# A change to a kernel

A Trainium2 kernel in raw Bass. Each change is traced through the code before it is run; then its result is given, and at the end why.

## The inputs

From the reference program:

~~~python
kernel_name = 'mk_flamingo_gated_d4_seqx_r4_a23e6f'
~~~

The reference program's inputs, by name, type and shape:

~~~text
x: float32 [8, 256, 256]
ctx_1024: float32 [8, 256, 256]
mask_BxS2_bf1: bool [8, 256]
g_xattn: float32 [4]
g_ffn: float32 [4]
L0_ffn_w_gate: float32 [704, 256]
L0_ffn_w_up: float32 [704, 256]
L0_ffn_w_down: float32 [256, 704]
L1_xattn_Wq: float32 [256, 1024]
L1_xattn_Wk: float32 [256, 1024]
L1_xattn_Wv: float32 [256, 1024]
L1_xattn_Wo: float32 [1024, 256]
L1_xattn_bo: float32 [256]
L1_ffn_gate_W: float32 [8, 256]
L1_ffn_w1_e: float32 [8, 256, 1024]
L1_ffn_w3_e: float32 [8, 256, 1024]
L1_ffn_w2_e: float32 [8, 1024, 256]
L1_ffn_w1_s: float32 [8, 256, 128]
L1_ffn_w3_s: float32 [8, 256, 128]
L1_ffn_w2_s: float32 [8, 128, 256]
L2_xattn_W_out: float32 [256, 256]
L2_xattn_b_out: float32 [256]
L2_ffn_w_gate: float32 [768, 256]
L2_ffn_w_up: float32 [768, 256]
L2_ffn_w_down: float32 [256, 768]
L3_ffn_w_gate: float32 [1024, 256]
L3_ffn_w_up: float32 [1024, 256]
L3_ffn_w_down: float32 [256, 1024]
~~~

## The kernel

This version passes the check below. Parts that the changes do not touch are left out, as marked.

~~~python
from contextlib import ExitStack
import concourse.bass as bass
from concourse import mybir
P = 128
F32 = mybir.dt.float32
F32R = mybir.dt.float32r
BF16 = mybir.dt.bfloat16
U32 = mybir.dt.uint32
I32 = mybir.dt.int32
U8 = mybir.dt.uint8
ALU = mybir.AluOpType
ACT = mybir.ActivationFunctionType
AX = mybir.AxisListType
B, S, D = 8, 256, 256
# ... lines 15 to 22 left out
        self.sem, self.per = sem, per
# ... lines 24 to 36 left out
    def sem(self, name):
        return self.ctx.enter_context(self.nc.semaphore(name))
# ... lines 39 to 61 left out
    def sem(self, name):
        self.sems.append(self.nc.alloc_semaphore(f"{self.name}_{name}"))
        return self.sems[-1]
# ... lines 65 to 78 left out
def schedule(eng, n, steps):
    most = max(lag for lag, _ in steps)
    def turn(u, par):
        for lag, step in steps:
            if not isinstance(u, int) or 0 <= u - lag < n:
                step(u - lag, (par - lag) % 2)
    first = most + 2 + most % 2
    for u in range(first):
        turn(u, u % 2)
    with eng.Fori(0, (n - first) // 2) as i:
        turn(2 * i + first, 0)
        turn(2 * i + first + 1, 1)
# ... lines 91 to 98 left out
class Norm:
# ... lines 100 to 116 left out
    def gpsimd_rstd(self, pool, t, par):
        nc = self.nc
        pool.wait_ge(self.var_ready, t + 1)
        nc.gpsimd.tensor_tensor(self.rstd[:, par:par + 1], self.mv[:, par, 1:2], self.core.eps[:, :],
                                ALU.add).then_inc(self.eps_added, 1)
# ... lines 122 to 132 left out
def residual(nc, dve, core, gate, update, t, x_done):
    nc.vector.scalar_tensor_tensor(core.x[:, t, :], update, gate, core.x[:, t, :], ALU.mult, ALU.add
# ... lines 135 to 185 left out
        before = [b + c for b, c in zip(self.base, self.count)]
# ... lines 187 to 193 left out
        st = Stage(nc, ctx, "load")
# ... lines 195 to 250 left out
        st = Stage(nc, ctx, "fa")
# ... lines 252 to 357 left out
class Fp4:
    BLOCK = 16
    STEPS = 7
    def __init__(self, nc, st, name, width, bufs=2):
# ... lines 362 to 393 left out
    def gpsimd(self, pool, n, par, dst, dst_free=None):
# ... lines 395 to 397 left out
        ch.link(nc.gpsimd.tensor_tensor(self.up[:, par, :], self.a[:, par, :], self.magic[:, par, :], ALU.add))
# ... lines 399 to 406 left out
def stage_fp4_ffn(nc, core, ins):
# ... lines 408 to 412 left out
    with ExitStack() as outer:
# ... lines 414 to 471 left out
        with ExitStack() as ctx:
# ... lines 473 to 558 left out
            def _(dve):
# ... lines 560 to 570 left out
                def ahead(t, par):
# ... lines 572 to 574 left out
                schedule(dve, TILES, ((2, front), (4, back), (0, ahead), (5, finish)))
            @block.gpsimd
            def _(pool):
                nc.gpsimd.memset(hq[:, :, FF:FP], 0.0).then_inc(padded, 1)
                def ahead(t, par):
# ... lines 580 to 586 left out
                schedule(pool, TILES, ((5, back), (2, front), (0, ahead)))
def stage_cross_attention(nc, core, ins):
    HEADS, DH = 16, 64
    INNER = HEADS * DH
    PAIRS = HEADS // 2
# ... lines 592 to 596 left out
    with ExitStack() as ctx:
        st = Stage(nc, ctx, "ca")
# ... lines 599 to 666 left out
        def _(pe):
            wm, wt = Walk(main, pe), Walk(turned, pe)
            def project(b):
# ... lines 670 to 679 left out
                for w, w_sem, src, use in ((wq, w_in[0], xT, x_use), (wk, w_in[1], cT, turned_use)):
                    pe.wait_ge(w_sem, 16)
                    wm.when_read(use)
                    for g in range(4):
                        ps, filled, _ = wm.fill()
                        for m in range(2):
                            for kt in range(KD):
                                pair = 2 * g + m
                                last = nc.tensor.matmul(ps[:, m * S:(m + 1) * S], w[:, kt, pair * P:(pair + 1) * P],
# ... lines 689 to 802 left out
        def _(dve):
            wm, wt = Walk(main, dve), Walk(turned, dve)
            dve.wait_ge(small_in, 32)
            nc.vector.tensor_scalar(mask_add[:, :, :].rearrange("p b s -> p (b s)"), mask8[:, :], -1.0, -NEG,
                                    ALU.add, ALU.mult).then_inc(mask_ready, 1)
# ... lines 808 to 816 left out
            def heads(b):
                for s in range(HEADS + LAG_V):
                    if s < HEADS:
# ... lines 820 to 822 left out
                        nc.vector.tensor_tensor(both, both, mask_add[:, bass.ds(b, 1), :].broadcast_to([P, 2, S]),
                                                ALU.add).then_inc(masked, 1)
# ... lines 825 to 863 left out
        def _(pool):
            nc.gpsimd.memset(qT[:, :, :, :], 0.0).then_inc(const, 1)
            pool.wait_ge(bias_ready, 1)
            with pool.Fori(0, TILES) as t:
                nc.gpsimd.tensor_tensor(core.x[:, t, :], core.x[:, t, :], bias[:, :], ALU.add).then_inc(bias_added, 1)
            norm.gpsimd_all(pool)
def stage_moe(nc, core, ins):
# ... lines 871 to 879 left out
    with ExitStack() as outer:
# ... lines 881 to 885 left out
        with ExitStack() as ctx:
# ... lines 887 to 900 left out
            before = st.sb("before", [P, P], BF16)
# ... lines 902 to 1002 left out
            def _(dve):
# ... lines 1004 to 1015 left out
                link(nc.vector.tensor_reduce(total[:, :], ex[:, :, :], AX.X, ALU.add))
# ... lines 1017 to 1030 left out
                nc.vector.tensor_tensor(both[:, :, :], chosen[:, 0, :, :], chosen[:, 1, :, :], ALU.add
# ... lines 1032 to 1036 left out
                for k in range(4):
                    d = 1 << k
                    link(nc.vector.tensor_copy(scan[:, k + 1, 0:d, :], scan[:, k, 0:d, :]))
                    link(nc.vector.tensor_tensor(scan[:, k + 1, d:TILES, :], scan[:, k, d:TILES, :],
                                                 scan[:, k, 0:TILES - d, :], ALU.add))
                counts = scan[:, 4, TILES - 1, :]
                link(nc.vector.tensor_scalar(tiles[:, 0, :], counts, 1.0 / P, (P - 1) / (2.0 * P), ALU.mult, ALU.add))
                link(nc.vector.tensor_scalar(tiles[:, 1, :], tiles[:, 0, :], MAGIC, None, ALU.add))
# ... lines 1045 to 1047 left out
                for k in range(4):
                    d = 1 << k
                    link(nc.vector.tensor_copy(starts[:, k + 1, 0:d], starts[:, k, 0:d]))
                    link(nc.vector.tensor_tensor(starts[:, k + 1, d:E + 1], starts[:, k, d:E + 1],
                                                 starts[:, k, 0:E + 1 - d], ALU.add))
                first = starts[:, 4, :]
                link(nc.vector.memset(table_f[:, 0:1], 0.0))
                link(nc.vector.tensor_copy(table_f[:, 1:E + 2], first[0:1, :]))
                link(nc.vector.tensor_copy(table[:, :], table_f[:, :]))
                link(nc.vector.tensor_tensor(place[:, 0, :, :], scan[:, 4, :, :], sums[:, :, :], ALU.subtract))
                link(nc.vector.tensor_tensor(place[:, 1, :, :], place[:, 0, :, :], ranks[:, :, :], ALU.add))
                link(nc.vector.scalar_tensor_tensor(place[:, 2, :, :], first[:, 0:E].unsqueeze(1).broadcast_to([P, TILES, E]),
                                                    float(P), place[:, 1, :, :], ALU.mult, ALU.add))
                for j in range(TOP):
                    link(nc.vector.tensor_tensor(picked[:, j, :, :], chosen[:, j, :, :], place[:, 2, :, :], ALU.mult))
                    link(nc.vector.tensor_reduce(slot_f[:, :, j], picked[:, j, :, :], AX.X, ALU.add))
# ... lines 1064 to 1066 left out
def moe_experts(nc, core, ins, x_list, y_list, table, slot):
# ... lines 1068 to 1071 left out
    with ExitStack() as ctx:
        st = Stage(nc, ctx, "me")
# ... lines 1074 to 1086 left out
        y_ps, y_ready, y_out = st.sem("y_ps"), st.sem("y_ready"), st.sem("y_out")
# ... lines 1088 to 1137 left out
        def _(pe):
# ... lines 1139 to 1144 left out
            def tile(t, buf):
# ... lines 1146 to 1156 left out
                if not isinstance(t, int):
                    pe.wait_ge(y_ready, t)
# ... lines 1159 to 1182 left out
        def _(act):
# ... lines 1184 to 1189 left out
            def store_y(t, turns):
                act.wait_ge(y_ready, turns)
# ... lines 1192 to 1207 left out
        def _(dve):
            def tile(t):
# ... lines 1210 to 1217 left out
                nc.vector.tensor_copy(y[:, :], ps_y[:, 0:D]).then_inc(y_ready, 1)
# ... lines 1219 to 1231 left out
def moe_combine(nc, core, y_list, slot, gate, shared_gate):
    TOP, BUFS = 2, 4
    with ExitStack() as ctx:
        st = Stage(nc, ctx, "mc")
# ... lines 1236 to 1262 left out
        def _(dve):
            dve.wait_ge(shared_in, 16)
            for t in range(TILES):
                ch = steps.turn(dve, t)
                ch.link(nc.vector.scalar_tensor_tensor(core.x[:, t, :], shared[:, t, :], shared_gate[:, :],
                                                       core.x[:, t, :], ALU.mult, ALU.add))
                dve.wait_ge(picked_in[t % BUFS], 16 * TOP * (t // BUFS + 1))
                ch.link(nc.vector.scalar_tensor_tensor(core.x[:, t, :], picked[:, t % BUFS, 0, :], gate[:, t, 0:1],
                                                       core.x[:, t, :], ALU.mult, ALU.add))
                nc.vector.scalar_tensor_tensor(core.x[:, t, :], picked[:, t % BUFS, 1, :], gate[:, t, 1:2],
                                               core.x[:, t, :], ALU.mult, ALU.add).then_inc(x_done, 1)
# ... lines 1274 to 1277 left out
def stage_local_attention(nc, core, ins):
    HEADS, W = 16, 64
    DH = D // HEADS
    PAIRS = HEADS // 2
    PK = PAIRS // KD
    UNITS = S // W
# ... lines 1284 to 1286 left out
    with ExitStack() as ctx:
        st = Stage(nc, ctx, "la")
# ... lines 1289 to 1293 left out
        own = st.sb("own", [P, 8])
# ... lines 1295 to 1314 left out
        def batches(eng, walks, prep, turn, front, back, final, finish):
            def batch(b, par, has_next=True, has_prev=True):
                for nb in range(UNITS):
# ... lines 1318 to 1322 left out
                    elif has_next:
# ... lines 1324 to 1345 left out
        PER = (2 * UNITS, 2 * UNITS, UNITS, 4)
# ... lines 1347 to 1373 left out
        def _(pe):
# ... lines 1375 to 1447 left out
            batches(pe, list(zip((ws, wt, wa, wm), PER)), prep, turn, front, back, final, nothing)
        @block.scalar
        def _(act):
# ... lines 1451 to 1484 left out
            batches(act, list(zip((ws, wt, wa, wm), PER)), prep, turn, front, nothing, final, nothing)
        @block.vector
        def _(dve):
# ... lines 1488 to 1536 left out
            batches(dve, list(zip((ws, wt, wa, wm), PER)), prep, nothing, front, back, final, finish)
        @block.gpsimd
        def _(pool):
# ... lines 1540 to 1542 left out
            nc.gpsimd.memset(own[:, :], 1.0).then_inc(const, 1)
            nc.gpsimd.memset(masks[:, :, :, :], 0.0).then_inc(const, 1)
            pool.wait_ge(const, 5)
            nc.gpsimd.affine_select(out=own[:, :], in_=own[:, :], compare_op=ALU.is_ge, fill=0.0, base=0,
                                    pattern=[[-DH, 8]], channel_multiplier=1).then_inc(const, 1)
            pool.wait_ge(const, 6)
            nc.gpsimd.affine_select(out=own[:, :], in_=own[:, :], compare_op=ALU.is_ge, fill=0.0, base=DH - 1,
# ... lines 1550 to 1564 left out
            def spread(b, par, nb):
# ... lines 1566 to 1570 left out
                for kt in range(KD):
                    last = nc.gpsimd.tensor_tensor(
                        qd[:, nb % 2, kt, :, :].rearrange("p j (h q) -> p (j h) q", h=2),
                        xT[:, par, kt, W * nb:W * (nb + 1)].unsqueeze(1).broadcast_to([P, 8, W]),
                        own[:, :].unsqueeze(2).broadcast_to([P, 8, W]), ALU.mult)
# ... lines 1576 to 1585 left out
            with pool.Fori(0, TILES) as t:
                nc.gpsimd.tensor_tensor(core.x[:, t, :], core.x[:, t, :], bias[:, :], ALU.add).then_inc(bias_added, 1)
            batches(pool, [(wm, 4)], prep, nothing, spread, nothing, final, finish)
QMAX = 32767.0
def stage_int_ffn(nc, core, ins):
# ... lines 1591 to 1594 left out
    with ExitStack() as outer:
# ... lines 1596 to 1601 left out
        with ExitStack() as ctx:
# ... lines 1603 to 1626 left out
            def _(sp):
                for w, name in enumerate(("L2_ffn_w_gate", "L2_ffn_w_up", "L2_ffn_w_down")):
                    cols = ins[name].shape[1]
                    sp.dma_start(nat[w].rearrange("p (r k) -> p r k", k=cols),
                                 ins[name].rearrange("(r p) k -> p r k", p=P)).then_inc(w_in[w], 16)
            @block.vector
            def _(dve):
# ... lines 1634 to 1637 left out
                for w in range(3):
# ... lines 1639 to 1648 left out
                    link(nc.vector.tensor_scalar(nat[w], wq[w], MAGIC, MAGIC, ALU.add, ALU.subtract))
# ... lines 1650 to 1669 left out
def int_gate_up(nc, core, wT, scal, gate, up):
    FF = gate.shape[2]
    HALF = FF // 2
    with ExitStack() as ctx:
        st = Stage(nc, ctx, "ig")
# ... lines 1675 to 1677 left out
        reach = st.sb("reach", [P, 2])
# ... lines 1679 to 1683 left out
        maxed, merged, reached, ends = st.sem("maxed"), st.sem("merged"), st.sem("reached"), Chain(st.sem("ends"), 12)
# ... lines 1685 to 1725 left out
        def _(dve):
            nc.vector.memset(all_max[:, :], 0.0).then_inc(cleared, 1)
            dve.wait_ge(cleared, 1)
            def quant(t, par):
                nc.vector.tensor_scalar(xr[:, par, :], core.xn[:, t, :], scal[:, 1:2], MAGIC, ALU.mult, ALU.add
# ... lines 1731 to 1736 left out
            def maxima(t, par):
# ... lines 1738 to 1742 left out
                nc.vector.tensor_tensor(all_max[:, :], all_max[:, :], tile_max[:, par, :], ALU.max
                                        ).then_inc(merged, 1)
                dve.wait_ge(merged, t + 1)
# ... lines 1746 to 1749 left out
            link(nc.vector.tensor_scalar(scal[:, 4:6], reach[:, :], scal[:, 0:1], 1.0 / QMAX, ALU.mult, ALU.mult))
# ... lines 1751 to 1754 left out
        def _(pool):
            pool.wait_ge(ends.sem, 1)
            nc.gpsimd.partition_all_reduce(reach[:, :], most[:, :], P, bass.bass_isa.ReduceOp.max).then_inc(reached, 1)
def int_gating(nc, core, scal, magic, gate, up):
    FF = gate.shape[2]
    SIG = 65536.0
    for phase in range(2):
        with ExitStack() as ctx:
            st = Stage(nc, ctx, f"ip{phase}")
            a, b, c, d, gi = (st.sb(n, [P, 2, FF]) for n in ("a", "b", "c", "d", "gi"))
            tile_max, all_max, reach = st.sb("tile_max", [P, 2]), st.sb("all_max", [P, 1]), st.sb("reach", [P, 1])
# ... lines 1766 to 1768 left out
            product, maxed, merged, reached = (st.sem(n) for n in ("product", "maxed", "merged", "reached"))
# ... lines 1770 to 1773 left out
            def _(act):
                nc.scalar.preload_act_table(ACT.Sigmoid)
                def first(t, par):
# ... lines 1777 to 1789 left out
                if phase == 0:
                    pipeline(act, TILES, first, second)
                else:
                    round_loop(act, TILES, first)
            @block.vector
            def _(dve):
                nc.vector.memset(all_max[:, :], 0.0).then_inc(cleared, 1)
                dve.wait_ge(cleared, 1)
                def integers(t, par):
                    if phase == 0:
                        nc.vector.tensor_scalar(b[:, par, :], up[:, t, :], scal[:, 7:8], MAGIC, ALU.mult, ALU.add
                                                ).then_inc(b_ready, 1)
                    dve.wait_ge(a_ready, t + 1)
                    if later(t):
                        dve.wait_ge(product, t - 1)
# ... lines 1805 to 1810 left out
                def sigmoid(t, par):
                    dve.wait_ge(sm_ready, t + 1)
                    if later(t):
                        dve.wait_ge(product, t - 1)
                    nc.vector.tensor_scalar(d[:, par, :], c[:, par, :], MAGIC, SIG - 1.0, ALU.subtract, ALU.min
                                            ).then_inc(si_ready, 1)
                def maxima(t, par):
                    dve.wait_ge(product, t + 1)
# ... lines 1819 to 1822 left out
                    nc.vector.tensor_tensor(all_max[:, :], all_max[:, :], tile_max[:, par:par + 1], ALU.max
                                            ).then_inc(merged, 1)
                    dve.wait_ge(merged, t + 1)
# ... lines 1826 to 1838 left out
                link(nc.vector.tensor_scalar(scal[:, 14:15], reach[:, :], unit, 1.0 / QMAX, ALU.mult, ALU.mult))
# ... lines 1840 to 1845 left out
            def _(pool):
                def body(t, par):
# ... lines 1848 to 1853 left out
                    nc.gpsimd.tensor_tensor(gate[:, t, :], gi[:, par, :], other, ALU.mult).then_inc(product, 1)
                round_loop(pool, TILES, body)
                pool.wait_ge(ends.sem, 1)
                nc.gpsimd.partition_all_reduce(reach[:, :], tile_max[:, 0:1], P, bass.bass_isa.ReduceOp.max
                                               ).then_inc(reached, 1)
def int_down(nc, core, tg, wdT, scal, magic, gate):
    FF = gate.shape[2]
    FT = FF // P
    with ExitStack() as ctx:
        st = Stage(nc, ctx, "id")
        norm = Norm(core, st)
        a, h = st.sb("a", [P, 2, FF]), st.sb("h", [P, 2, FF])
        hT = st.sb("hT", [P, 2, FT, P])
        ps_h = [st.ps(f"ps_h{j}", [P, 512]) for j in range(2)]
        ps_o = [st.ps(f"ps_o{j}", [P, 512]) for j in range(2)]
        a_ready, h_ready, h_ps, hT_ready, out_ps, x_done = (st.sem(n) for n in (
            "a_ready", "h_ready", "h_ps", "hT_ready", "out_ps", "x_done"))
        block = ctx.enter_context(nc.Block())
        @block.scalar
        def _(act):
            def front(t, par):
                if later(t):
                    act.wait_ge(h_ready, t - 1)
                nc.scalar.activation(a[:, par, :], gate[:, t, :], ACT.Identity, scale=scal[:, 13:14],
                                     bias=magic[:, :]).then_inc(a_ready, 1)
            def back(t, par):
                for c in range(2):
                    act.wait_ge(h_ps, 2 * t + c + 1)
                    if later(t):
                        act.wait_ge(out_ps, t - 1)
                    nc.scalar.activation(hT[:, par, 3 * c:3 * c + 3, :].rearrange("p k n -> p (k n)"),
                                         ps_h[c][:, 0:3 * P], ACT.Copy).then_inc(hT_ready, 1)
            schedule(act, TILES, ((0, front), (2, back)))
        @block.tensor
        def _(pe):
            def front(t, par):
                pe.wait_ge(h_ready, t + 1)
                if not isinstance(t, int) or t >= 1:
                    pe.wait_ge(hT_ready, 2 * t)
                for c in range(2):
                    for j in range(3):
                        f = 3 * c + j
                        last = nc.tensor.transpose(ps_h[c][:, j * P:(j + 1) * P], h[:, par, f * P:(f + 1) * P],
                                                   core.ident[:, :])
                    last.then_inc(h_ps, 1)
            def back(t, par):
                if later(t):
                    pe.wait_ge(x_done, t - 1)
                for c in range(2):
                    pe.wait_ge(hT_ready, 2 * t + c + 1)
                    for j in range(3):
                        f = 3 * c + j
                        last = nc.tensor.matmul(ps_o[par][:, 0:D], hT[:, par, f, :], wdT[:, f, :],
                                                start=(f == 0), stop=(f == FT - 1))
                last.then_inc(out_ps, 1)
            schedule(pe, TILES, ((2, front), (3, back)))
        @block.vector
        def _(dve):
            def front(t, par):
                dve.wait_ge(a_ready, t + 1)
                if later(t):
                    dve.wait_ge(h_ps, 2 * (t - 1))
                nc.vector.tensor_scalar(h[:, par, :], a[:, par, :], MAGIC, QMAX, ALU.subtract, ALU.min
                                        ).then_inc(h_ready, 1)
            def back(t, par):
                dve.wait_ge(out_ps, t + 1)
                residual(nc, dve, core, scal[:, 16:17], ps_o[par][:, 0:D], t, x_done)
                norm.vector_stats(dve, t, par, x_done)
            schedule(dve, TILES, ((1, front), (3, back), (4, lambda t, par: norm.vector_apply(dve, t, par))))
        @block.gpsimd
        def _(pool):
            norm.gpsimd_all(pool)
def stage_scan(nc, core, ins):
    TB, TG = 16, 4
    NBLK, NG = S // TB, S // TG
    LR = 1.0 / D
    ROW = TG * S + TG
    PAIRS = NBLK * (NBLK + 1) // 2
    gd = nc.dram_tensor("scan_g", [B, NG * ROW], F32, kind="Internal").ap()
    band = nc.dram_tensor("scan_g_band", [NG, B, TG, 2 * TG], F32, kind="Internal").ap()
    with ExitStack() as outer:
        keep = Stage(nc, outer, "sc")
        p0 = keep.sb("p0", [P, KD, B, S])
        gm = keep.sb("gm", [P, PAIRS, B, TB])
        y_all = keep.sb("y_all", [P, KD, B, S])
# ... lines 1939 to 1944 stand in the diff
        st = Stage(nc, ctx, "sp")
        xs, cs = st.sb("xs", [P, 2, 2, D]), st.sb("cs", [P, 2, 2, D])
        xT, cT = st.sb("xT", [P, 2, KD, S]), st.sb("cT", [P, 2, KD, D])
        gs = st.sb("gs", [P, 2, 2, S])
        ps_x, ps_c, ps_p, ps_g = (st.ps(n, [P, 2, 2, S]) for n in ("ps_x", "ps_c", "ps_p", "ps_g"))
# ... lines 1950 to 1956 stand in the diff
            load_batches(sp, core, ins, xs, xs_in, lambda e, n: e.wait_ge(turned, n),
                         cs, cs_in, lambda e, n: e.wait_ge(turned, n))
            for b in range(B):
                sp.wait_ge(g_out[b % 2], 16 * (b // 2 + 1))
# ... lines 1961 to 1967 stand in the diff
            pool.wait_ge(gm_clear, 1)
        @block.tensor
        def _(pe):
            def front(b, par):
                pe.wait_ge(xs_in[par], 16 * (b // 2 + 1))
                pe.wait_ge(cs_in[par], 16 * (b // 2 + 1))
                if later(b):
                    pe.wait_ge(xT_ready, b - 1)
                    pe.wait_ge(cT_ready, b - 1)
                for src, ps in ((xs, ps_x), (cs, ps_c)):
                    for kt in range(KD):
                        for h in range(2):
                            last = nc.tensor.transpose(ps[:, par, kt, h * P:(h + 1) * P],
                                                       src[:, par, h, kt * P:(kt + 1) * P], core.ident[:, :])
                last.then_inc(turned, 1)
            def back(b, par):
                pe.wait_ge(xT_ready, b + 1)
                pe.wait_ge(cT_ready, b + 1)
                if later(b):
                    pe.wait_ge(p0_ready, b - 1)
                    pe.wait_ge(gs_ready, b - 1)
                for lhs, ps in ((cT, ps_p), (xT, ps_g)):
                    for h in range(2):
                        for kt in range(KD):
                            last = nc.tensor.matmul(ps[:, par, h, :], lhs[:, par, kt, h * P:(h + 1) * P],
                                                    xT[:, par, kt, :], start=(kt == 0), stop=(kt == KD - 1))
                last.then_inc(products, 1)
            pipeline(pe, B, front, back)
        @block.scalar
        def _(act):
            def front(b, par):
                act.wait_ge(turned, b + 1)
                if later(b):
                    act.wait_ge(products, b - 1)
                nc.scalar.activation(xT[:, par, :, :], ps_x[:, par, :, :], ACT.Copy).then_inc(xT_ready, 1)
            def back(b, par):
                act.wait_ge(products, b + 1)
                if later(b):
                    act.wait_ge(g_out[par], 16 * (b // 2))
                nc.scalar.activation(gs[:, par, :, :], ps_g[:, par, :, :], ACT.Copy, scale=LR).then_inc(gs_ready, 1)
            def store(b, par):
                act.wait_ge(gs_ready, b + 1)
                act.dma_start(gd[bass.ds(b, 1), 0:S * S].rearrange("o (h p t) -> p (o h) t", p=P, t=S),
                              gs[:, par, :, :]).then_inc(g_out[par], 16)
            def back_and_store(b, par):
                back(b, par)
                store(b, par)
            pipeline(act, B, front, back_and_store)
        @block.vector
        def _(dve):
            def front(b, par):
                dve.wait_ge(turned, b + 1)
                if later(b):
                    dve.wait_ge(products, b - 1)
                nc.vector.tensor_copy(cT[:, par, :, :], ps_c[:, par, :, :]).then_inc(cT_ready, 1)
            def back(b, par):
                dve.wait_ge(products, b + 1)
                nc.vector.tensor_scalar(p0[:, :, bass.ds(b, 1), :].rearrange("p h o t -> p (h o) t"),
                                        ps_p[:, par, :, :], 1.0, None, ALU.mult).then_inc(p0_ready, 1)
            pipeline(dve, B, front, back)
def scan_steps(nc, core, gd, band, p0, gm, y_all, LR, TB, TG):
    NBLK, NG = S // TB, S // TG
# ... lines 2030 to 2036 stand in the diff
        v = st.sb("v", [P, C, S])
        nq = st.sb("nq", [P, 2, C])
        adds = st.sb("adds", [P, 2, C, 2 * TG])
        left = st.sb("left", [P, 2, C, 2 * TG])
        far = st.sb("far", [P, C, TG])
        az = st.sb("az", [P, 2, C, 1 + TG])
        ra = st.sb("ra", [P, C])
        z = st.sb("z", [P, 2, KD, TG, B])
        zT = st.sb("zT", [P, NBLK, KD, P])
        ps_z = [st.ps(f"ps_z{j}", [P, 512]) for j in range(2)]
        acc = [st.ps(f"acc{j}", [P, KD, 512]) for j in range(2)]
        gb_in = [st.sem(f"gb_in{j}") for j in range(2)]
        gm_in = [st.sem(f"gm_in{n}") for n in range(NBLK)]
        v_ready, y_ready, yz_ready, z_ready = (st.sem(n) for n in ("v_ready", "y_ready", "yz_ready", "z_ready"))
        z_ps, zT_ready, acc_ready, merged = (st.sem(n) for n in ("z_ps", "zT_ready", "acc_ready", "merged"))
        own = st.sem("own")
        block = ctx.enter_context(nc.Block())
# ... lines 2054 to 2061 stand in the diff
                groups = band.rearrange("n b i c -> n (b i c)")
                full = PER if k < NBLK - 1 else PER - 1
                sp.dma_start(gb[:, k % 2, 0:full, :, :, :].rearrange("p g b i c -> p (g b i c)"),
                             groups[PER * k:PER * k + full, :].rearrange("n r -> (n r)").partition_broadcast(P)
                             ).then_inc(gb_in[k % 2], 16)
# ... lines 2067 to 2083 stand in the diff
        def _(act):
            nc.scalar.preload_act_table(ACT.Sigmoid)
            for t in range(S):
                m, i = divmod(t, TG)
                act.wait_ge(v_ready, t + 1)
                nc.scalar.activation(y_all[:, :, :, t], by_batch(v[:, :, t]), ACT.Sigmoid).then_inc(y_ready, 1)
                if m < SENT:
                    if i == 0 and m >= 2:
                        act.wait_ge(z_ready, m - 1)
                    nc.scalar.activation(az[:, m % 2, :, 1 + i], v[:, :, t], ACT.Sigmoid).then_inc(yz_ready, 1)
                if i == 1 and 0 < m <= SENT:
                    k, g = divmod(m - 1, PER)
                    rows = slice(32 * g, 32 * (g + 1))
                    act.wait_ge(z_ps, m)
                    nc.scalar.activation(zT[rows, k, :, :].rearrange("p h n -> p (h n)"),
                                         ps_z[(m - 1) % 2][rows, 0:KD * P], ACT.Copy).then_inc(zT_ready, 1)
        @block.vector
        def _(dve):
            count = [0]
            def step(ins):
                ins.then_inc(own, 1)
                count[0] += 1
                return count[0]
            def product(out, t, c0, c1):
                m, i = divmod(t, TG)
                k, g = divmod(m, PER)
                return nc.vector.tensor_tensor(
                    by_batch(out), gb[:, k % 2, g, :, i, c0:c1].unsqueeze(1).broadcast_to([P, KD, B, c1 - c0]),
                    y_all[:, :, :, t:t + 1].broadcast_to([P, KD, B, c1 - c0]), ALU.mult)
# ... lines 2113 to 2136 stand in the diff
                    else:
                        n = 1 + i if m < SENT else 1
                        if n > 1:
# ... lines 2140 to 2150 stand in the diff
                        past = p0[:, :, :, TG:2 * TG]
# ... lines 2152 to 2174 stand in the diff
                    dve.wait_ge(own, ra_done)
                    dve.wait_ge(yz_ready, t + 1)
                    if m >= 2:
                        dve.wait_ge(z_ps, m - 1)
                    nc.vector.tensor_tensor(z[:, m % 2, :, :, :].rearrange("p h i b -> p h b i"),
# ... lines 2180 to 2188 stand in the diff
            def start_block(n):
                for h in range(KD):
                    nc.tensor.matmul(acc[n % 2][:, h, 0:P], core.ident[:, :], p0[:, h, :, TB * n:TB * (n + 1)],
                                     start=True, stop=True, skip_group_check=True)
# ... lines 2193 to 2199 stand in the diff
                rows = slice(32 * g, 32 * (g + 1))
# ... lines 2201 to 2216 stand in the diff
                for h in range(KD):
                    last = nc.tensor.matmul(ps_z[m % 2][rows, h * P:(h + 1) * P],
# ... lines 2219 to 2238 stand in the diff
        st = Stage(nc, ctx, "so")
        norm = Norm(core, st)
        ps = [st.ps(f"ps{j}", [P, 512]) for j in range(4)]
        y_ps, x_done = st.sem("y_ps"), st.sem("x_done")
        block = ctx.enter_context(nc.Block())
        @block.tensor
        def _(pe):
            for t in range(TILES):
                b, half = divmod(t, 2)
                if t >= 4:
                    pe.wait_ge(x_done, t - 3)
                for h in range(KD):
                    last = nc.tensor.transpose(ps[t % 4][:, h * P:(h + 1) * P],
                                               y_all[:, h, b, half * P:(half + 1) * P], core.ident[:, :])
                last.then_inc(y_ps, 1)
        @block.vector
        def _(dve):
            def front(t, j):
                dve.wait_ge(y_ps, t + 1)
                residual(nc, dve, core, tg, ps[j][:, 0:D], t, x_done)
                norm.vector_stats(dve, t, j % 2, x_done)
            def back(t, j):
                norm.vector_apply(dve, t, j % 2)
            front(0, 0)
            with dve.Fori(0, TILES // 4 - 1) as i:
                for j in range(4):
                    front(4 * i + j + 1, (j + 1) % 4)
                    back(4 * i + j, j)
            for t in range(TILES - 4, TILES):
                if t + 1 < TILES:
                    front(t + 1, (t + 1) % 4)
                back(t, t % 4)
        @block.gpsimd
        def _(pool):
            norm.gpsimd_all(pool)
def stage_bit_ffn(nc, core, ins):
    FF = ins["L3_ffn_w_gate"].shape[0]
    FT = FF // P
    N = FF * KD
    AMAX = 127.0
    with ExitStack() as outer:
        keep = Stage(nc, outer, "bf")
        wT = keep.sb("wT", [P, 2, KD, FF], BF16)
        wdT = keep.sb("wdT", [P, FT, D], BF16)
        ident16 = keep.sb("ident16", [P, P], BF16)
        magic = keep.sb("magic", [P, 2])
        wscale = keep.sb("wscale", [P, 3])
        xmax, xr, xs = (keep.sb(n, [P, TILES]) for n in ("xmax", "xr", "xs"))
        c_up = keep.sb("c_up", [P, TILES])
        c_out = keep.sb("c_out", [P, 1])
        with ExitStack() as ctx:
            st = Stage(nc, ctx, "bw")
            nat = [st.sb(f"nat{w}", [P, N]) for w in range(3)]
            tern = [st.sb(f"tern{w}", [P, N], BF16) for w in range(3)]
            part, total = st.sb("part", [P, 3]), st.sb("total", [P, 3])
            inv = st.sb("inv", [P, 3])
            ps = st.ps("ps", [P, 2, 2 * 512], BF16)
            w_in = [st.sem(f"w_in{w}") for w in range(3)]
            steps = Chain(st.sem("steps"), 40)
            ones_ready, summed, reduced, clipped, tern_ready, filled, copied = (st.sem(n) for n in (
                "ones_ready", "summed", "reduced", "clipped", "tern_ready", "filled", "copied"))
            block = ctx.enter_context(nc.Block())
            parts, ready = [], []
            for w in range(2):
                for kt in range(KD):
                    for r0 in range(0, FT, 4):
                        parts.append(([tern[w][:, r * D + kt * P:r * D + (kt + 1) * P] for r in range(r0, r0 + 4)],
                                      wT[:, w, kt, r0 * P:(r0 + 4) * P]))
                        ready.append((tern_ready, w + 1))
            for kt in range(FT):
                parts.append(([tern[2][:, r * FF + kt * P:r * FF + (kt + 1) * P] for r in range(2)], wdT[:, kt, :]))
                ready.append((tern_ready, 3))
            @block.sync
            def _(sp):
                for w, name in enumerate(("L3_ffn_w_gate", "L3_ffn_w_up", "L3_ffn_w_down")):
                    cols = ins[name].shape[1]
                    sp.dma_start(nat[w][:, :].rearrange("p (r k) -> p r k", k=cols),
                                 ins[name].rearrange("(r p) k -> p r k", p=P)).then_inc(w_in[w], 16)
            @block.vector
            def _(dve):
# ... lines 2319 to 2327 left out
                for w in range(3):
                    dve.wait_ge(w_in[w], 16)
                    nc.vector.tensor_reduce(part[:, w:w + 1], nat[w][:, :], AX.X, ALU.add,
                                            apply_absolute_value=True).then_inc(summed, 1)
# ... lines 2332 to 2334 left out
                for w in range(3):
                    link(nc.vector.tensor_scalar(nat[w][:, :], nat[w][:, :], inv[:, w:w + 1], 1.0, ALU.mult, ALU.min))
                    nc.vector.tensor_scalar(nat[w][:, :], nat[w][:, :], -1.0, MAGIC, ALU.max, ALU.add
# ... lines 2338 to 2342 left out
            def _(pool):
                pool.wait_ge(summed, 3)
                nc.gpsimd.partition_all_reduce(total[:, :], part[:, :], P, bass.bass_isa.ReduceOp.add
# ... lines 2346 to 2359 left out
def bit_tiles(nc, core, wT, wdT, ident16, magic, xr, xs, wscale, c_up, c_out):
# ... lines 2361 to 2364 left out
    with ExitStack() as ctx:
        st = Stage(nc, ctx, "bt")
# ... lines 2367 to 2429 left out
        def _(dve):
            def integers(t, par):
# ... lines 2432 to 2434 left out
                nc.vector.tensor_scalar(xi[:, par, :], xa[:, par, :], MAGIC, MAGIC, ALU.add, ALU.subtract
                                        ).then_inc(xi_ready, 1)
            def product(t, par):
                for c in range(2):
                    dve.wait_ge(sg_ready, 2 * t + c + 1)
                    dve.wait_ge(up_ps, 2 * t + c + 1)
                    if later(t):
                        dve.wait_ge(ha_ready, t - 1)
                    nc.vector.tensor_tensor(hp[:, par, c * HALF:(c + 1) * HALF], sg[:, par, c * HALF:(c + 1) * HALF],
                                            ps_u[c][:, :], ALU.mult).then_inc(hp_ready, 1)
                dve.wait_ge(hp_ready, 2 * t + 2)
                nc.vector.tensor_reduce(hmax[:, par:par + 1], hp[:, par, :], AX.X, ALU.max,
                                        apply_absolute_value=True).then_inc(small, 1)
                dve.wait_ge(small, SMALL * t + 1)
                nc.vector.tensor_scalar(hsc[:, par:par + 1], hmax[:, par:par + 1], c_up[:, bass.ds(t, 1)], 1e-5,
                                        ALU.mult, ALU.max).then_inc(small, 1)
                dve.wait_ge(small, SMALL * t + 2)
                nc.vector.reciprocal(hinv[:, par:par + 1], hsc[:, par:par + 1]).then_inc(small, 1)
                dve.wait_ge(small, SMALL * t + 3)
                nc.vector.tensor_scalar(to_int[:, par:par + 1], hinv[:, par:par + 1], c_up[:, bass.ds(t, 1)], AMAX,
                                        ALU.mult, ALU.mult).then_inc(small, 1)
                nc.vector.tensor_scalar(gate[:, bass.ds(t, 1)], hsc[:, par:par + 1], c_out[:, :], None, ALU.mult
                                        ).then_inc(small, 1)
# ... lines 2458 to 2463 left out
            def add(t, par):
                dve.wait_ge(out_ps, t + 1)
                residual(nc, dve, core, gate[:, bass.ds(t, 1)], ps_o[par][:, 0:D], t, x_done)
            schedule(dve, TILES, ((3, round_h), (2, product), (4, add), (0, integers)))
# ... lines 2468 to 2520 left out
        st = Stage(nc, ctx, "store")
# ... lines 2522 to 2548 left out
~~~

## The check

Each version is built for the chip and then run in the instruction-level simulator with its race detector on. The run must end, and the outputs must be finite and agree with the reference within bounds. A version can fail by a data race, a semaphore race, a deadlock, NaN or inf, wrong values, a read of memory that it has not written, or a refusal by the build. The simulator fills memory that was never written with NaN and refuses most reads of bytes that still belong to an earlier tile.

## Change 1, to the kernel above

~~~diff
--- before.py
+++ after.py
@@ -1939,6 +1939,12 @@
         scan_products(nc, core, ins, gd, band, p0, gm, LR, TG)
         scan_steps(nc, core, gd, band, p0, gm, y_all, LR, TB, TG)
         scan_output(nc, core, y_all)
+def gram_pair(n, k):
+    return n * (n + 1) // 2 + k
+def load_gram(sp, gd, gm, b, n):
+    TB = 16
+    rows = gd[b, 0:S * S].rearrange("(k s t) -> s k t", s=TB, t=S)
+    return sp.dma_start(gm[b:P:B, gram_pair(n, 0):gram_pair(n, n) + 1, b, :], rows[:, 0:n + 1, TB * n:TB * (n + 1)])
 def scan_products(nc, core, ins, gd, band, p0, gm, LR, TG):
     NG = S // TG
     with ExitStack() as ctx:
@@ -1950,7 +1956,7 @@
         xs_in, cs_in, g_out = [[st.sem(f"{n}{j}") for j in range(2)] for n in ("xs_in", "cs_in", "g_out")]
         turned, xT_ready, cT_ready, products, p0_ready, gs_ready = (st.sem(n) for n in (
             "turned", "xT_ready", "cT_ready", "products", "p0_ready", "gs_ready"))
-        band_out, gm_clear = st.sem("band_out"), st.sem("gm_clear")
+        band_out, gm_clear, gm_in = st.sem("band_out"), st.sem("gm_clear"), st.sem("gm_in")
         block = ctx.enter_context(nc.Block())
         @block.sync
         def _(sp):
@@ -1961,7 +1967,12 @@
                 rows = gd[b, :].rearrange("(n r) -> n r", n=NG)[:, 0:TG * S].rearrange("n (i t) -> n i t", t=S)
                 sp.dma_start(band[0:NG - 1, b, :, :], rows[0:NG - 1, :, 0:2 * TG]).then_inc(band_out, 16)
                 sp.dma_start(band[NG - 1, b, :, 0:TG], rows[NG - 1, :, 0:TG]).then_inc(band_out, 16)
+                if b == 0:
+                    sp.wait_ge(gm_clear, 1)
+                for n in range(2):
+                    load_gram(sp, gd, gm, b, n).then_inc(gm_in, 16)
             sp.wait_ge(band_out, 2 * 16 * B)
+            sp.wait_ge(gm_in, 2 * 16 * B)
         @block.gpsimd
         def _(pool):
             nc.gpsimd.memset(gm[:, :, :, :], 0.0).then_inc(gm_clear, 1)
@@ -2030,7 +2041,7 @@
     PER = TB // TG
     C = KD * B
     SENT = NG - 2
-    SPLIT = (0, 1, 2)
+    QUARTER = (0, 1, 0, 1, 2, 3, 0, 1, 0, 1, 2, 3, 0, 1, 2, 3)
     with ExitStack() as ctx:
         st = Stage(nc, ctx, "ss")
         gb = st.sb("gb", [P, 2, PER, B, TG, 2 * TG])
@@ -2054,8 +2065,6 @@
         def by_batch(ap):
             return ap.rearrange("p (h b) -> p h b", b=B) if len(ap.shape) == 2 else ap.rearrange(
                 "p (h b) t -> p h b t", b=B)
-        def pair(n, k):
-            return n * (n + 1) // 2 + k
         @block.sync
         def _(sp):
             def load_band(k):
@@ -2067,17 +2076,11 @@
                 if full < PER:
                     sp.dma_start(gb[:, k % 2, full, :, :, 0:TG],
                                  band[NG - 1, :, :, 0:TG].partition_broadcast(P)).then_inc(gb_in[k % 2], 16)
-            def load_gm(n):
+            load_band(0)
+            load_band(1)
+            for k in range(2, NBLK):
                 for b in range(B):
-                    rows = gd[b, 0:S * S].rearrange("(k s t) -> s k t", s=TB, t=S)
-                    sp.dma_start(gm[b:P:B, pair(n, 0):pair(n, n) + 1, b, :],
-                                 rows[:, 0:n + 1, TB * n:TB * (n + 1)]).then_inc(gm_in[n], 16)
-            load_band(0)
-            load_gm(0)
-            load_band(1)
-            load_gm(1)
-            for k in range(2, NBLK):
-                load_gm(k)
+                    load_gram(sp, gd, gm, b, k).then_inc(gm_in[k], 16)
                 sp.wait_ge(v_ready, TB * (k - 1) + 1)
                 load_band(k)
         @block.scalar
@@ -2113,24 +2116,22 @@
             def decayed(out, t, src, n):
                 return nc.vector.scalar_tensor_tensor(
                     out, nq[:, t % 2, :].unsqueeze(2).broadcast_to([P, C, n]), 1.0, src, ALU.add, ALU.mult)
+            nq_done, summed = {}, [0]
+            def square(t):
+                yt = y_all[:, :, :, t]
+                dve.wait_ge(y_ready, t + 1)
+                nq_done[t] = step(nc.vector.scalar_tensor_tensor(by_batch(nq[:, t % 2, :]), yt, -LR, yt,
+                                                                 ALU.mult, ALU.mult))
             def token(t):
                 m, i = divmod(t, TG)
                 behind = TG - 1 - i
                 reach = behind if m == NG - 1 else behind + TG
                 old = behind if i == 0 else reach
-                yt = y_all[:, :, :, t]
-                if t % TB == 0:
-                    k = t // TB
-                    dve.wait_ge(gb_in[k % 2], 16 * (k // 2 + 1) + (16 if k == NBLK - 1 else 0))
-                dve.wait_ge(y_ready, t + 1)
-                if reach == 0:
-                    return
-                nq_done = step(nc.vector.scalar_tensor_tensor(by_batch(nq[:, t % 2, :]), yt, -LR, yt,
-                                                              ALU.mult, ALU.mult))
-                adds_done = step(product(adds[:, t % 2, :, 0:old], t, i + 1, i + 1 + old))
-                first = 1 if i in SPLIT else old
-                dve.wait_ge(own, nq_done)
-                left_done = step(decayed(left[:, t % 2, :, 0:first], t, v[:, :, t + 1:t + 1 + first], first))
+                first = old if i == TG - 1 else 1
+                add, lft = adds[:, t % 2, :, :], left[:, t % 2, :, :]
+                step(product(add[:, :, 0:old], t, i + 1, i + 1 + old))
+                dve.wait_ge(own, max(nq_done[t], summed[0]))
+                left_done = step(decayed(lft[:, :, 0:first], t, v[:, :, t + 1:t + 1 + first], first))
                 if m < NG - 1:
                     if i == 0:
                         a_done = step(decayed(az[:, m % 2, :, 0:1], t, az[:, 1 - m % 2, :, 0:1], 1))
@@ -2140,11 +2141,9 @@
                             dve.wait_ge(yz_ready, t)
                         a_done = step(decayed(az[:, m % 2, :, 0:n], t, az[:, m % 2, :, 0:n], n))
                 dve.wait_ge(own, left_done)
-                nc.vector.tensor_tensor(v[:, :, t + 1:t + 1 + first], adds[:, t % 2, :, 0:first],
-                                        left[:, t % 2, :, 0:first], ALU.add).then_inc(v_ready, 1)
-                if old > first:
-                    left_done = step(decayed(left[:, t % 2, :, first:old], t, v[:, :, t + 1 + first:t + 1 + old],
-                                             old - first))
+                nc.vector.tensor_tensor(v[:, :, t + 1:t + 1 + first], add[:, :, 0:first], lft[:, :, 0:first], ALU.add
+                                        ).then_inc(v_ready, 1)
+                cols = slice(t + 1 + first, t + 1 + old)
                 if i == 2 and m < NG - 1:
                     c0 = (m + 1) % PER * TG
                     if m == 0:
@@ -2152,23 +2151,25 @@
                     else:
                         past = acc[(m + 1) // PER % 2][:, :, 0:P].rearrange("p h (b t) -> p h b t", b=B)[
                             :, :, :, c0:c0 + TG]
+                    left_done = step(decayed(lft[:, :, first:old], t, v[:, :, cols], old - first))
+                    if m > 0:
                         dve.wait_ge(acc_ready, m)
                     dve.wait_ge(own, a_done)
                     nc.vector.tensor_tensor(by_batch(far[:, :, :]), past,
                                             by_batch(az[:, m % 2, :, 0:1]).broadcast_to([P, KD, B, TG]), ALU.mult
                                             ).then_inc(merged, 1)
+                    dve.wait_ge(own, left_done)
+                    left_done = step(nc.vector.tensor_tensor(lft[:, :, first:old], lft[:, :, first:old],
+                                                             add[:, :, first:old], ALU.add))
+                    square(t + 1)
+                    dve.wait_ge(merged, m + 1)
+                    dve.wait_ge(own, left_done)
+                    summed[0] = step(nc.vector.tensor_tensor(v[:, :, cols], lft[:, :, first:old], far[:, :, :], ALU.add))
+                    return
                 if old > first:
-                    dve.wait_ge(own, left_done)
-                    rest_done = step(nc.vector.tensor_tensor(v[:, :, t + 1 + first:t + 1 + old],
-                                                             adds[:, t % 2, :, first:old],
-                                                             left[:, t % 2, :, first:old], ALU.add))
+                    left_done = step(decayed(lft[:, :, first:old], t, v[:, :, cols], old - first))
                 if i == 0 and m < NG - 1:
                     step(product(v[:, :, TG * (m + 1):TG * (m + 2)], t, TG, 2 * TG))
-                if i == 2 and m < NG - 1:
-                    dve.wait_ge(own, rest_done)
-                    dve.wait_ge(merged, m + 1)
-                    cols = v[:, :, TG * (m + 1):TG * (m + 2)]
-                    step(nc.vector.tensor_tensor(cols, cols, far[:, :, :], ALU.add))
                 if i == TG - 1 and m < SENT:
                     dve.wait_ge(own, a_done)
                     ra_done = step(nc.vector.reciprocal(ra[:, :], az[:, m % 2, :, 0]))
@@ -2180,9 +2181,18 @@
                                             by_batch(az[:, m % 2, :, 1:1 + TG]),
                                             by_batch(ra[:, :].unsqueeze(2)).broadcast_to([P, KD, B, TG]), ALU.mult
                                             ).then_inc(z_ready, 1)
+                if old > first:
+                    dve.wait_ge(own, left_done)
+                    step(nc.vector.tensor_tensor(v[:, :, cols], add[:, :, first:old], lft[:, :, first:old], ALU.add))
+                if t + 1 < S - 1:
+                    square(t + 1)
             step(nc.vector.memset(az[:, 1, :, 0:1], 1.0))
             nc.vector.tensor_copy(by_batch(v[:, :, 0:TG]), p0[:, :, :, 0:TG]).then_inc(v_ready, 1)
-            for t in range(S):
+            square(0)
+            for t in range(S - 1):
+                if t % TB == 0:
+                    k = t // TB
+                    dve.wait_ge(gb_in[k % 2], 16 * (k // 2 + 1) + (16 if k == NBLK - 1 else 0))
                 token(t)
         @block.tensor
         def _(pe):
@@ -2193,7 +2203,7 @@
             def whole(n, k):
                 for h in range(KD):
                     nc.tensor.matmul(acc[n % 2][:, h, 0:P], zT[:, k, h, :],
-                                     gm[:, pair(n, k), :, :].rearrange("p b t -> p (b t)"),
+                                     gm[:, gram_pair(n, k), :, :].rearrange("p b t -> p (b t)"),
                                      start=False, stop=True, skip_group_check=True)
             def group(n, m, c0):
                 k, g = divmod(m, PER)
@@ -2201,16 +2211,16 @@
                 for h in range(KD):
                     last = nc.tensor.matmul(
                         acc[n % 2][:, h, 0:P].rearrange("p (b t) -> p b t", b=B)[:, :, c0:TB],
-                        zT[rows, k, h, :], gm[rows, pair(n, k), :, c0:TB],
+                        zT[rows, k, h, :], gm[rows, gram_pair(n, k), :, c0:TB],
                         start=False, stop=True, skip_group_check=True)
                 return last
-            pe.wait_ge(gm_in[0], 16 * B)
             start_block(0)
-            pe.wait_ge(gm_in[1], 16 * B)
             start_block(1)
             for m in range(SENT):
                 k, g = divmod(m, PER)
                 rows = slice(32 * g, 32 * (g + 1))
+                ahead = k + 2 if g >= 2 else k + 1
+                share = [n for n in range(ahead - 1) if QUARTER[n] == (g - 2) % PER] if ahead < NBLK else []
                 pe.wait_ge(z_ready, m + 1)
                 if m >= 2:
                     pe.wait_ge(zT_ready, m - 1)
@@ -2219,20 +2229,21 @@
                                             z[:, m % 2, h, :, :].rearrange("p i b -> p (i b)"), core.ident[:, :],
                                             start=True, stop=True)
                 last.then_inc(z_ps, 1)
+                if g == 2 and ahead < NBLK:
+                    pe.wait_ge(gm_in[ahead], 16 * B)
+                    start_block(ahead)
+                elif g != 2:
+                    for s in share[0:2]:
+                        whole(ahead, s)
                 pe.wait_ge(zT_ready, m + 1)
                 if g < 2:
                     group(k, m, TG * (g + 2)).then_inc(acc_ready, 1)
                 else:
                     group(k + 1, m, 0).then_inc(acc_ready, 1)
-                if k + 1 < NBLK and g < 2:
+                if g < 2 and k + 1 < NBLK:
                     group(k + 1, m, 0)
-                    for s in range(k * (g + 1) // 3, k * (g + 2) // 3):
-                        whole(k + 1, s)
-                if k + 2 < NBLK and g == PER - 1:
-                    pe.wait_ge(gm_in[k + 2], 16 * B)
-                    start_block(k + 2)
-                    for s in range((k + 1) // 3):
-                        whole(k + 2, s)
+                for s in share if g == 2 else share[2:]:
+                    whole(ahead, s)
 def scan_output(nc, core, y_all):
     tg = core.tg[:, 3:4]
     with ExitStack() as ctx:
~~~

### Trace

1. Hunks in order.
 - `gram_pair` and `load_gram` become module functions. They touch `gm` and `gd`.
 - `scan_products` gains semaphore `gm_in`. The sync queue loads blocks n=0,1 of `gm` for each b and waits for `2 * 16 * B`.
 - `SPLIT` is replaced by the 16-entry table `QUARTER`.
 - The sync queue of `scan_steps` loads blocks 2..15 only.
 - The vector engine's `token` is reordered. `square(t + 1)` runs ahead, and `summed`, `add` and `lft` are new. The loop covers S-1 tokens.
 - The tensor engine loses its waits for `gm_in[0]` and `gm_in[1]`. `start_block(ahead)` moves to g == 2, and the `whole` calls are spread by `share`. These touch `acc`, `zT`, `gm` and `p0`.

2. Are the early `gm` loads ordered? `load_gram(..., b, n)` reads `gd[b, 0:S*S]` after `sp.wait_ge(g_out[b % 2], 16 * (b // 2 + 1))`. For b=0 that is 16, and for b=7 it is 64. The scalar queue waits for `16 * (b // 2)` before it refills `gs[par]`, so only one store per semaphore is in flight and the full count belongs to batch b. The memset of `gm` is covered by `sp.wait_ge(gm_clear, 1)` at b == 0. The end wait is 2·16·8 = 256 over 16 loads, the full total, so no partial count can satisfy it. This closes, and it also covers the two `gm_in` waits removed from the tensor engine.

3. Band slots: `load_band(k)` waits for `v_ready >= 16(k-1)+1`. The initial copy makes `v_ready` 1 and token t makes it t+2, so token 16(k-1)-1 has done its product. For k=2 the count is 17, reached by token 15. Slot k%2 is free by then. The last block waits for 16·8+16 = 144, matching eight full loads plus the extra one.

4. Vector token, i=0, t=0. `square(0)` waits for `y_ready` 1 and gives `nq_done[0]` = 2, after the memset of `az` (1). The v copy is covered because `y_ready` 1 follows `v_ready` 1. `old` is 3 and `first` is 1. The product for columns 4..8 writes next-group v, the rest add writes v[2:4], and `square(1)` comes after both. Token 1 waits for `nq_done[1]`, which is later than both steps.

5. Middle token with i=2, m=5, t=22. `old` is 5, `first` is 1 and `cols` is 24:28. The decay goes to `lft`, `far` comes from `acc`, the in-place add waits for `left_done`, and `square(23)` follows. The last add waits for `merged` 6 and the newest `left_done`. Since `square(23)` precedes that add, is v[24:28] read too early at token 23? No: `dve.wait_ge(own, max(nq_done[t], summed[0]))` takes the later count. `nq[(t+1)%2]` was last read by token t-1, whose steps all precede `nq_done[t]`. `far` is rewritten only after the following token has waited for `summed`.

6. Last tokens: t=254 has m=63, i=2, `old` = 1, so it does only the first add. `v_ready` reaches 256, and the scalar engine's t=255 needs 256. No wait in this block now covers `y_ready` 256. Does the next block read an unfinished column? `scan_products` ends in the same way: its last `p0` write, counted by `p0_ready` 8, has no waiter in its block, yet `p0` is read in the next. Block exit therefore carries completion in this code, and a hang is excluded by the counts.

7. Reuse of `acc`. `start_block(k+2)` at m=4k+2 overwrites `acc[k % 2]`. The last vector read of block k is at M=4k+2, i=2, and completes (`merged`) before z of the same m. The tensor engine has waited for `z_ready` m+1, so that read is over. Writes issued after the `acc_ready` increment at m go to the other pair of banks: at g<2 the reader uses block k and the writes go to k+1; at g>=2 the reader uses k+1 and the writes go to k+2. No bank is shared, so the collision rule stated in the Trainium skill's "PSUM — Partial Sum Buffer" is kept.

8. Is every `whole(ahead, s)` issued after all of `zT` block s exists? `whole` reads `zT[:, k, h, :]`, all 128 partitions. The scalar engine fills it by `rows = slice(32 * g, 32 * (g + 1))`, one quarter per m, counted by `zT_ready`.
 - m=0, m=1: ahead=1, `range(0)`, nothing.
 - m=2: k=0, g=2, `ahead = k + 2` = 2. `share` is [n in range(1) if QUARTER[n] == 0]. `QUARTER[0]` is 0, so `share = [0]`. The tensor engine waits for `gm_in[2]` at 128, runs `start_block(2)`, waits for `zT_ready` 3, runs `group(1, 2, 0)`, then the closing loop with `share if g == 2` issues `whole(2, 0)`.
 
9. What is in `zT[:, 0]` at that point? `zT_ready` 3 covers m=0,1,2, that is partitions 0..95. Partitions 96..127 are written for m=3. That activation waits for `act.wait_ge(z_ps, 4)`, and the fourth `z_ps` increment comes from the tensor iteration m=3, behind `whole(2, 0)` in program order. Matmuls start and complete in program order by the Trainium skill's "TensorE: Matmul & The Clock Gate". So those 32 partitions are unwritten on every schedule. The printed code has no memset of `zT`; its only writer is that activation.

10. Could the old code have done this? Its g=3 branch issued `whole(k + 2, s)` for s < (k+1)//3, so at k=0 none and at k=2 only s=0, a finished block. The new table permits s=k in the early quarters.

11. Second instance: m=7, k=1, g=3, ahead=3, `(g - 2) % PER` = 1, `QUARTER[1]` = 1, `share = [1]`. `share[0:2]` runs before `pe.wait_ge(zT_ready, 8)`, with only `zT_ready` 6 waited for. `zT[:, 1]` rows 96..127 are unwritten and rows 64..95 are not waited for either. A race on those rows is possible there, but it comes later than m=2. At ahead=6, s=4 has QUARTER 2 and runs at k=5, which is sound.

12. Weighing: the matmul at m=2 reads a quarter of `zT` block 0 before anything has written it, with no dependence on timing. Those bytes are either NaN fill or the remains of a tile from an earlier block. The missing contribution of m=3 would also make values wrong, and NaN would spread through `acc`, but the unwritten read comes first. The forecast is an uninitialised read in `whole(2, 0)`, ahead of the possible race at m=7.

Verdict before the run: it reads memory that it has not written, or goes out of bounds (chance of passing: 3 in 100).

### Result

The version read memory that it had not written, or went out of bounds.

~~~text
RuntimeError: Attempt to read data for sbuf tensor ss_zT (id: 227) accessed memory that's potentially conflicting with
  - id_hT (line 59, 
~~~

## Trying a fix

Steps 8, 9 and 12 found it: the message's `ss_zT` (id 227) is the `zT` whose last quarter `whole(2, 0)` reads unwritten, over old `id_hT` bytes. The text is cut after "line 59". Step 11's slip is the same: the newest block, `ahead - 2`, needs quarter 2 or 3.

~~~diff
--- before.py
+++ after.py
@@ -2221,5 +2221,6 @@
                 rows = slice(32 * g, 32 * (g + 1))
                 ahead = k + 2 if g >= 2 else k + 1
-                share = [n for n in range(ahead - 1) if QUARTER[n] == (g - 2) % PER] if ahead < NBLK else []
+                share = [n for n in range(ahead - 1) if max(QUARTER[n], 2 if n == ahead - 2 else 0) == (g - 2) % PER
+                         ] if ahead < NBLK else []
                 pe.wait_ge(z_ready, m + 1)
                 if m >= 2:
~~~

Quarters 2 and 3 fall at m = 4(ahead - 1) and the next m. Iteration m - 1 has waited for `zT_ready` m, so all four quarters of block `ahead - 2` are written even for `share[0:2]`. Each s still runs once, before the g == 2 `acc_ready` increment that releases the block. Older blocks keep their quarters, and no count or space changes. What remains is a fault elsewhere, in the reordered vector steps or early `gm` loads, which the first error hid. Chance of passing: 88 in 100.

The patched version passed the check.

The pass confirms the cause; it says nothing of a chip, where the patched version was not run. The patch cures both the m=2 read and the m=7 race and adds no wait. It gives up the early slots of block `ahead - 2`, which keeps quarters 2 and 3. "needs quarter 2 or 3" is too strong: quarter 1 would also serve behind the g == 3 `pe.wait_ge(zT_ready, m + 1)`. No other printed place needs mending.

## Why change 1 failed

The deciding rule is a data dependence in the code: `whole(ahead, s)` reads all 128 partitions of block s, so all four quarters must be in place. The old g == 3 branch took only s < (k + 1) // 3, never s = k.

A chip would be harmed (not run): matmuls run in program order by the Trainium skill's "TensorE: Matmul & The Clock Gate", so stale rows enter `acc` and the m=3 term never reaches block 2 through `whole(2, 0)`.

The trace in hindsight. The forecast before the run was right. Steps 8 and 9 decided it.

Step 11 is false in "with only `zT_ready` 6 waited for" and "rows 64..95 are not waited for either". The iteration m=6 ran `pe.wait_ge(zT_ready, 7)`, so rows 64..95 are covered. Its "rows 96..127 are unwritten" is also too strong: `z_ps` 8 is already issued before `whole(3, 1)`, so that write is merely unordered with the read.

That second fault never showed in a run and is absent from the patched version: n=1 moves to m=8, after the wait for `zT_ready` 8. The result settles step 12's alternative of NaN fill or an earlier tile: an earlier tile.

To carry over. When a table or schedule moves a matmul earlier, list every partition that it reads and check that each writer's completion is waited for before the read. Where a writer itself waits for something on the reader's queue, check that this is issued before the read. Test the newest block that the table can select in each quarter, before and after the wait of that iteration.
